# A change to a kernel

A Trainium2 kernel in Tile for eight cores. Each change is traced through the code before it is run; then its result is given, and at the end why.

## The inputs

From the reference program:

~~~python
kernel_name = 'mk_decoder_postln_d1_seqx_r4_5f543e'
~~~

The reference program's inputs, by name, type and shape, before any split over the cores:

~~~text
x: bfloat16 [4, 512, 512]
ctx_2048: bfloat16 [4, 512, 512]
L0_attn_Wq: bfloat16 [512, 512]
L0_attn_Wk: bfloat16 [512, 512]
L0_attn_Wv: bfloat16 [512, 512]
L0_attn_Wp: bfloat16 [512, 512]
L0_xattn_w: bfloat16 [512]
L0_xattn_u: bfloat16 [512]
L0_ffn_gate_w: bfloat16 [1408, 512]
L0_ffn_up_w: bfloat16 [1408, 512]
L0_ffn_down_w: bfloat16 [512, 1408]
L0_ffn_gate_s: bfloat16 [1408]
L0_ffn_up_s: bfloat16 [1408]
L0_ffn_down_s: bfloat16 [512]
~~~

## The kernel

This version passes the check below.

~~~python
import functools
from contextlib import ExitStack
import concourse.bass as bass
import concourse.tile as tile
from concourse import mybir
from concourse.libnrt import (
    TRN2_NUM_CORES_PER_NODE,
    PhysicalAddress,
    get_dma_mask_from_physical,
    logical_to_physical_core_id,
)
F32 = mybir.dt.float32
BF16 = mybir.dt.bfloat16
F16 = mybir.dt.float16
I16 = mybir.dt.int16
ALU = mybir.AluOpType
ACTF = mybir.ActivationFunctionType
AX = mybir.AxisListType
ET = mybir.EngineType
NODE = TRN2_NUM_CORES_PER_NODE
GROUP = [list(range(8))]
H16 = 1536.0
LN127 = 4.844187086458591
SQ32 = 5.656854249492381
EPS = 1e-5
EPSQ = EPS / 127.0
RSCALE = -0.6931471805599453 / 128.0
RBIAS = 0.6931471805599453 * (127.0 - 0.0430)
def input_shard_spec():
    batch = ("core_a", "core_b")
    return {
        "x": (batch, None, None),
        "ctx_2048": (batch, None, "hbm"),
        "L0_xattn_w": ("hbm",),
        "L0_xattn_u": ("hbm",),
        "L0_ffn_gate_w": ("hbm", batch),
        "L0_ffn_up_w": ("hbm", batch),
        "L0_ffn_down_w": (("core_a", "core_b", "hbm"), None),
        "L0_ffn_down_s": (("core_a", "core_b", "hbm"),),
    }
@functools.cache
def core_plan(node_id_4):
    phys_of = [logical_to_physical_core_id(lg, node_id_4, trn_type="TRN2") for lg in range(NODE)]
    progs = {}
    for lg, ps in enumerate(phys_of):
        progs[ps] = (lg % 8, phys_of[lg ^ 1], phys_of[lg - lg % 8])
    return tuple(progs[p] for p in range(NODE))
def engines_for(src, dst, count, taken=0):
    free = get_dma_mask_from_physical(src, dst) & ~taken
    mine = [e for e in range(16) if free >> e & 1][:count]
    assert len(mine) == count
    return sum(1 << e for e in mine)
def kernel(tc, ins, outs):
    nc = tc.nc
    out = outs[0]
    same = core_plan(0) == core_plan(1)
    st = ExitStack()
    sb = st.enter_context(tc.sbuf_pool(name="sb", bufs=1))
    wk = st.enter_context(tc.sbuf_pool(name="wk", bufs=2))
    ps = st.enter_context(tc.psum_pool(name="ps", bufs=1))
    def psml(dt=F32, n=512):
        return ps.tile([128, n], dt, tag="sml", bufs=2, name="psml")
    gT = sb.tile([128, 8, 704], BF16, name="gT")
    uT = sb.tile([128, 8, 704], BF16, name="uT")
    dT = sb.tile([128, 8, 704], BF16, name="dT")
    yall = [sb.tile([128, 2, 256], BF16, name=f"yall{g}") for g in range(2)]
    kbuf = sb.tile([128, 2, 512], F16, name="kbuf")
    yfull = sb.tile([128, 2, 2, 2, 128], BF16, name="yfull")
    fin = [sb.tile([128, 8, 512], BF16, name=f"fin{t}") for t in range(2)]
    cc = st.enter_context(
        tc.collective(
            replica_groups=GROUP,
            shared_outs=[x[:] for x in (gT, uT, dT, *yall, kbuf, yfull, *fin)],
            sems=15,
        )
    )
    early = tc.sbuf_pool(name="early", bufs=1)
    ea = early.__enter__()
    psearly = tc.psum_pool(name="psearly", bufs=1)
    pse = psearly.__enter__()
    def pqk():
        return pse.tile([128, 512], F32, tag="qk", bufs=4, name="pqk")
    def pw(dt=F32, n=512):
        return pse.tile([128, n], dt, tag="w", bufs=2, name="pw")
    xv = ins["x"][0].rearrange("(n p) c -> p n c", p=128)
    xt = ea.tile([128, 4, 512], BF16, name="xt")
    nc.sync.dma_start(out=xt[:, 0:2, :], in_=xv[:, 0:2, :])
    nc.sync.dma_start(out=xt[:, 2:4, :], in_=xv[:, 2:4, :])
    pid = nc.sync.partition_id()
    j = pid % 2
    W = {}
    for nm in ("Wq", "Wk", "Wv"):
        wv = ins["L0_attn_" + nm].rearrange("(n p) c -> p n c", p=128)
        t = ea.tile([128, 4, 512], BF16, name=nm)
        nc.sync.dma_start(out=t[:, 0:2, :], in_=wv[:, bass.ds(j * 2, 2), :])
        nc.sync.dma_start(out=t[:, 2:4, :], in_=wv[:, bass.ds(2 - j * 2, 2), :])
        W[nm] = t
    wp = sb.tile([128, 4, 512], BF16, name="wp")
    nc.sync.dma_start(out=wp[:], in_=ins["L0_attn_Wp"].rearrange("(n p) c -> p n c", p=128))
    W["Wp"] = wp
    gw = ea.tile([128, 2, 6, 128], BF16, name="gw")
    for i, nm in enumerate(("gate", "up")):
        src = ins[f"L0_ffn_{nm}_w"]
        nc.sync.dma_start(out=gw[:, i, 0:5, :], in_=src[0:640, :].rearrange("(n p) c -> p n c", p=128))
        nc.sync.dma_start(out=gw[0:64, i, 5, :], in_=src[640:704, :])
    dw = ea.tile([64, 1408], BF16, name="dw")
    nc.sync.dma_start(out=dw[:], in_=ins["L0_ffn_down_w"][:, :])
    dscol = sb.tile([64, 1], BF16, name="dscol")
    nc.sync.dma_start(out=dscol[:], in_=ins["L0_ffn_down_s"].rearrange("(p o) -> p o", o=1))
    srow = sb.tile([22, 128], BF16, name="srow")
    nc.sync.dma_start(out=srow[0:11, :], in_=ins["L0_ffn_gate_s"].rearrange("(n p) -> n p", p=128))
    nc.sync.dma_start(out=srow[11:22, :], in_=ins["L0_ffn_up_s"].rearrange("(n p) -> n p", p=128))
    wurow = sb.tile([4, 128], BF16, name="wurow")
    nc.sync.dma_start(out=wurow[0:2, :], in_=ins["L0_xattn_w"].rearrange("(n p) -> n p", p=128))
    nc.sync.dma_start(out=wurow[2:4, :], in_=ins["L0_xattn_u"].rearrange("(n p) -> n p", p=128))
    ctxt = ea.tile([128, 4, 256], BF16, name="ctxt")
    nc.sync.dma_start(out=ctxt[:], in_=ins["ctx_2048"][0].rearrange("(n p) c -> p n c", p=128))
    xown = sb.tile([128, 2, 512], BF16, name="xown")
    for t in range(2):
        nc.sync.dma_start(out=xown[:, t : t + 1, :], in_=xv[:, bass.ds(j + 2 * t, 1), :])
    st.enter_context(tc.manual_schedule(engines={ET.PE, ET.Activation, ET.DVE, ET.Pool}))
    def ident(dt, val, name):
        t = sb.tile([128, 128], dt, name=name)
        nc.gpsimd.memset(t[:], 0.0)
        nc.gpsimd.affine_select(
            out=t[:], in_=t[:], pattern=[[-1, 128]], compare_op=ALU.not_equal, fill=val, base=0, channel_multiplier=1
        )
        return t
    onesb = sb.tile([128, 128], BF16, name="onesb")
    nc.gpsimd.memset(onesb[:], 1.0)
    ones512 = ea.tile([128, 512], BF16, name="ones512")
    nc.gpsimd.memset(ones512[:], 1.0)
    idh = ident(F16, 1.0, "idh")
    idb = ident(BF16, 1.0, "idb")
    ones32 = sb.tile([128, 128], F32, name="ones32")
    nc.gpsimd.memset(ones32[:], 1.0)
    onesh = sb.tile([128, 1], F16, name="onesh")
    nc.gpsimd.memset(onesh[:], 1.0)
    cb = sb.tile([128, 3], F32, name="cb")
    for i, v in enumerate((-H16, -0.5, RBIAS)):
        nc.gpsimd.memset(cb[:, i : i + 1], v)
    c_nh, c_mhalf, c_rb = (cb[:, i : i + 1] for i in range(3))
    warm = sb.tile([128, 1], F32, name="warm")
    nc.scalar.activation(warm[:], cb[:, 1:2], ACTF.Exp)
    qk = sb.tile([128, 4, 2, 8, 64], BF16, name="qk")
    nc.gpsimd.memset(qk[:, :, :, :, 32:64], 0.0)
    nc.gpsimd.memset(qk[:, :, 1, :, 32:34], 1.0)
    vaug = sb.tile([128, 4, 8, 33], BF16, name="vaug")
    nc.gpsimd.memset(vaug[:], 0.0)
    neg128 = sb.tile([128, 128], BF16, name="neg128")
    nc.gpsimd.memset(neg128[:], -128.0)
    xs = sb.tile([128, 4], F32, name="xs")
    xa = sb.tile([128, 4], F32, name="xa")
    xq = ea.tile([128, 4, 512], F16, name="xq")
    xT = ea.tile([128, 4, 512], BF16, name="xT")
    def x_scale():
        for h2 in (slice(0, 2), slice(2, 4)):
            nc.vector.tensor_reduce(xs[:, h2], xt[:, h2, :], axis=AX.X, op=ALU.max, apply_absolute_value=True)
        nc.vector.tensor_scalar(xs[:], xs[:], EPS, None, op0=ALU.max)
        nc.vector.reciprocal(xa[:], xs[:])
        nc.vector.tensor_scalar(xa[:], xa[:], 127.0, None, op0=ALU.mult)
        for t in range(4):
            nc.vector.tensor_scalar(xq[:, t, :], xt[:, t, :], xa[:, t : t + 1], H16, op0=ALU.mult, op1=ALU.add)
    def x_transpose(t):
        pt = psml(F16, 512)
        for c in range(4):
            nc.tensor.transpose(pt[:, c * 128 : (c + 1) * 128], xq[:, t, c * 128 : (c + 1) * 128], idh[:])
        nc.scalar.activation(
            xT[:, :, t * 128 : (t + 1) * 128], pt[:].rearrange("p (c k) -> p c k", c=4), ACTF.Identity, bias=c_nh
        )
    wsum = sb.tile([128, 4], F32, name="wsum")
    ws = sb.tile([128, 4], F32, name="ws")
    wrs = sb.tile([128, 4], F32, name="wrs")
    wT = ea.tile([128, 4, 768], BF16, name="wT")
    wpT = sb.tile([128, 4, 512], BF16, name="wpT")
    c3 = [sb.tile([128, 4, 2 - i], F32, name=f"c3{i}") for i in range(2)]
    names = ("Wq", "Wk", "Wv", "Wp")
    tots = {}
    def wsum_act(i):
        scr = ea.tile([128, 2048], BF16, name="scr")
        nc.scalar.activation(
            scr[:], W[names[i]][:].rearrange("p a b -> p (a b)"), ACTF.Abs, accum_out=wsum[:, i : i + 1]
        )
    def wsum_act_end(i):
        p1 = pw()
        nc.tensor.matmul(p1[:, 0:1], lhsT=ones32[:], rhs=wsum[:, i : i + 1], start=True, stop=True)
        tots[i] = p1[:, 0:1]
        if i == 3:
            nc.scalar.copy(wrs[:, 3:4], p1[:, 0:1])
            tots[i] = wrs[:, 3:4]
    def wsum_and(i):
        wabs = ea.tile([128, 2048], BF16, name="wabs")
        flat = W[names[i]][:].rearrange("p a b -> p (a b)")
        nc.vector.tensor_scalar(wabs[:].bitcast(I16), flat.bitcast(I16), 0x7FFF, None, op0=ALU.bitwise_and)
        return wabs
    def wsum_mm(i, wabs):
        p1 = pw()
        for k in range(4):
            nc.tensor.matmul(p1[:], lhsT=onesb[:], rhs=wabs[:, k * 512 : (k + 1) * 512], start=k == 0, stop=k == 3)
        tots[i] = p1
    def wsum_pe_end(i):
        nc.vector.tensor_reduce(wsum[:, i : i + 1], tots[i][:], axis=AX.X, op=ALU.add)
        tots[i] = wsum[:, i : i + 1]
    def ternary(i, ntiles):
        one = slice(i, i + 1)
        nc.vector.tensor_scalar(ws[:, one], tots[i], 1.0 / (512 * 512), EPS, op0=ALU.mult, op1=ALU.max)
        nc.vector.reciprocal(wrs[:, one], ws[:, one])
        if i < 3:
            nc.vector.tensor_scalar(c3[i // 2][:, :, i % 2], xs[:], ws[:, one], 1.0 / 127.0**2, op0=ALU.mult, op1=ALU.mult)
        src = W[names[i]][:, 0:ntiles, :]
        if i == 3:
            ti, tw = src.bitcast(I16), src
        else:
            ti = ea.tile([128, 2, 512], I16, bufs=2, name="wi")[:]
            tw = ea.tile([128, 2, 512], BF16, bufs=2, name="tw")[:]
        nc.vector.tensor_scalar(ti, src, wrs[:, one], 1.0, op0=ALU.mult, op1=ALU.min)
        nc.vector.tensor_scalar(tw, ti, -1.0, None, op0=ALU.max)
        return tw
    def w_transpose(i, tw):
        pt = pw(BF16, 1024)
        pv = pt[:].rearrange("p (c o) -> p c o", c=4)
        for c in range(4):
            for o in range(2):
                nc.tensor.transpose(pv[:, c, o * 128 : (o + 1) * 128], tw[:, o, c * 128 : (c + 1) * 128], idb[:])
        if i == 1:
            nc.scalar.copy(wT[:, 0:2, 256:512], pv[:, 0:2, :])
            return lambda: nc.vector.tensor_copy(wT[:, 2:4, 256:512], pv[:, 2:4, :])
        nc.scalar.copy(wT[:, :, i * 256 : (i + 1) * 256], pv)
    def wp_transpose(tw, cp):
        pt = psml(BF16, 1024)
        pv = pt[:].rearrange("p (c o) -> p c o", c=2)
        for c in range(2):
            for o in range(4):
                cs = slice((2 * cp + c) * 128, (2 * cp + c + 1) * 128)
                nc.tensor.transpose(pv[:, c, o * 128 : (o + 1) * 128], tw[:, o, cs], idb[:])
        nc.vector.tensor_copy(wpT[:, 2 * cp : 2 * cp + 2, :], pv)
    qT = sb.tile([128, 4, 512], BF16, name="qT")
    kT = sb.tile([128, 4, 512], BF16, name="kT")
    pv_of = {}
    def head_scales(m, tp, lo, nw_, tag):
        n = 8 * nw_
        cbc = c3[lo // 2][:, 2 * tp : 2 * tp + 2, :].rearrange("p t w -> p (t w)").unsqueeze(2)
        cbc = cbc.to_broadcast([128, 2 * nw_, 8])
        d, rm, a = (wk.tile([128, 2, n], F32, name=x + tag) for x in ("d", "rm", "a"))
        v = {x: y[:].rearrange("p t (w h) -> p (t w) h", w=nw_) for x, y in (("m", m), ("d", d), ("rm", rm), ("a", a))}
        return a, d, [
            lambda: nc.vector.tensor_tensor(v["d"], v["m"], cbc, op=ALU.mult),
            lambda: nc.vector.tensor_scalar(d[:], d[:], EPSQ, None, op0=ALU.max),
            lambda: nc.vector.reciprocal(rm[:], d[:]),
            lambda: nc.vector.scalar_tensor_tensor(v["a"], v["rm"], 127.0, cbc, op0=ALU.mult, op1=ALU.mult),
        ]
    def qk_mm(t):
        sp = pqk()
        for c in range(4):
            nc.tensor.matmul(
                sp[:], lhsT=xT[:, c, t * 128 : (t + 1) * 128], rhs=wT[:, c, 0:512], start=c == 0, stop=c == 3
            )
        return sp
    def qk_max(m, sp, k):
        nc.vector.tensor_reduce(
            m[:, k, :], sp[:].rearrange("p (h d) -> p h d", d=32), axis=AX.X, op=ALU.max, apply_absolute_value=True
        )
    tis = {}
    def qk_round(t, sp, a):
        tis[t] = ea.tile([128, 16, 32], I16, bufs=4, name="ti")
        nc.vector.tensor_tensor(
            tis[t][:], sp[:].rearrange("p (h d) -> p h d", d=32),
            a[:, t % 2, :].unsqueeze(2).to_broadcast([128, 16, 32]), op=ALU.mult,
        )
    def qk_deq(t, w, d, eng):
        hh = slice(8 * w, 8 * w + 8)
        eng.tensor_tensor(
            qk[:, t, w, :, 0:32], tis[t][:, hh, :], d[:, t % 2, hh].unsqueeze(2).to_broadcast([128, 8, 32]),
            op=ALU.mult,
        )
    def qk_transpose(t, w):
        dst = (qT, kT)[w]
        pt = psml(BF16, 512)
        for hp in range(4):
            nc.tensor.transpose(
                pt[:, hp * 128 : (hp + 1) * 128],
                qk[:, t, w, 2 * hp : 2 * hp + 2, :].rearrange("p h d -> p (h d)"), idb[:],
            )
        nc.scalar.copy(dst[:, :, t * 128 : (t + 1) * 128], pt[:].rearrange("p (i k) -> p i k", i=4))
    vss = [ea.tile([128, 2, 8, 32], F32, name=f"vs{tp}") for tp in range(2)]
    def v_mm(tp):
        sp = pw()
        for t in range(2):
            for c in range(4):
                nc.tensor.matmul(
                    sp[:, t * 256 : (t + 1) * 256], lhsT=xT[:, c, (2 * tp + t) * 128 : (2 * tp + t + 1) * 128],
                    rhs=wT[:, c, 512:768], start=c == 0, stop=c == 3,
                )
        nc.scalar.copy(vss[tp][:].rearrange("p t h d -> p (t h d)"), sp[:])
    def v_quant(tp):
        m = wk.tile([128, 2, 8], F32, name="mv")
        a, d, steps = head_scales(m, tp, 2, 1, "v")
        def finish():
            tv = ea.tile([128, 2, 8, 32], I16, name="tv")
            nc.gpsimd.tensor_tensor(tv[:], vss[tp][:], a[:].unsqueeze(3).to_broadcast([128, 2, 8, 32]), op=ALU.mult)
            nc.gpsimd.tensor_tensor(
                vaug[:, 2 * tp : 2 * tp + 2, :, 0:32], tv[:], d[:].unsqueeze(3).to_broadcast([128, 2, 8, 32]),
                op=ALU.mult,
            )
        return [
            lambda: nc.vector.tensor_reduce(m[:], vss[tp][:], axis=AX.X, op=ALU.max, apply_absolute_value=True),
            *steps, finish,
        ]
    mine = [ea.tile([128, 704], BF16, name=f"mine{i}") for i in range(3)]
    mps = {}
    def ffn_weights(i):
        if i < 2:
            pt = psml(BF16, 1024)
            for n in range(6):
                rows = 128 if n < 5 else 64
                nc.tensor.transpose(pt[:, n * 128 : n * 128 + rows], gw[0:rows, i, n, :], idb[0:rows, 0:rows])
            mps[i] = [(pt, 0, 704)]
        else:
            dscf = sb.tile([64, 1], F32, name="dscf")
            nc.gpsimd.tensor_copy(dscf[:], dscol[:])
            dsdiag = sb.tile([64, 64], BF16, name="dsdiag")
            nc.gpsimd.tensor_tensor(dsdiag[:], idb[0:64, 0:64], dscf[:].to_broadcast([64, 64]), op=ALU.mult)
            mps[i] = []
            for lo, hi in ((0, 6), (6, 11)):
                pt = psml(F32, 512)
                for n in range(lo, hi):
                    nc.tensor.matmul(
                        pt[:, (n - lo) * 64 : (n - lo + 1) * 64], lhsT=dw[:, n * 128 : (n + 1) * 128], rhs=dsdiag[:],
                        start=True, stop=True,
                    )
                mps[i].append((pt, lo * 64, hi * 64))
    def ffn_copy(i):
        for pt, lo, hi in mps[i]:
            nc.scalar.copy(mine[i][:, lo:hi], pt[:, 0 : hi - lo])
    def ffn_bcast(i):
        dst = (gT, uT, dT)[i]
        inc = cc.remote_dma_broadcast_einops(dst[:], mine[i][:], remote_sem=cc.sems[i], repeat="R p f -> S p R f")
        cc.wait_inc(cc.sems[i], inc, acquire=[dst[:]])
    scol = sb.tile([128, 22], F32, name="scol")
    wu = sb.tile([128, 4], F32, name="wu")
    nw = sb.tile([128, 2], F32, name="nw")
    vT = sb.tile([128, 2, 512], BF16, name="vT")
    def small_prep():
        pt = psml(BF16, 1024)
        nc.tensor.transpose(pt[:, 0:22], srow[:], idb[0:22, 0:22])
        nc.tensor.transpose(pt[:, 32:36], wurow[:], idb[0:4, 0:4])
        nc.scalar.copy(scol[:], pt[:, 0:22])
        nc.scalar.copy(wu[:], pt[:, 32:36])
        nc.gpsimd.tensor_scalar(nw[:], wu[:, 0:2], -1.0, 0.0, op0=ALU.mult, op1=ALU.add)
        pt = psml(BF16, 1024)
        for c in range(2):
            for t in range(4):
                nc.tensor.transpose(
                    pt[:, c * 512 + t * 128 : c * 512 + (t + 1) * 128], ctxt[:, t, c * 128 : (c + 1) * 128], idb[:]
                )
        nc.scalar.copy(vT[:].rearrange("p c t -> p (c t)"), pt[:])
    def pmx(dt=F32, n=1024):
        return psl.tile([128, n], dt, tag="mx", bufs=2, name="pmx")
    def pst(dt=F32, n=512):
        return psl.tile([128, n], dt, tag="st", bufs=2, name="pst")
    def arms(engines=(ET.Pool,)):
        for arm in tc.SwitchCoreId(list(engines), n=NODE if same else 4 * NODE):
            yield arm.pa.phys, core_plan(arm.node_id_4 & 1 if not same else 0)[arm.pa.phys]
    def xfer(dst_phys, mask, sem, src, dst):
        pa = PhysicalAddress.from_phys(dst_phys)
        return bass.RemoteDMATransfer(
            dma_engine_mask=mask, srcs=[src], dsts=[bass.Dst(dst, rid=pa.rid, pnc=pa.pnc, write_sem=sem.sem)],
            alu_op=bass.HOSTGEN_ALU_COPY,
        )
    yd = sb.tile([128, 4, 256], BF16, name="yd")
    yT = sb.tile([128, 2, 512], BF16, name="yT")
    qTm = sb.tile([128, 4, 512], BF16, name="qTm")
    hs = (slice(0, 64), slice(64, 128))
    nms = {}
    small = []
    def run_small(n=1):
        for _ in range(min(n, len(small))):
            small.pop(0)()
    sps_of = {}
    def s_mm(i, times=1):
        hp, t = divmod(i, 4)
        sps_of[i] = pmx()
        for i_ in [0, 1] * times:
            nc.tensor.matmul(
                sps_of[i][:, i_ * 512 : (i_ + 1) * 512], lhsT=qT[hs[i_], hp, t * 128 : (t + 1) * 128],
                rhs=kT[hs[i_], hp, :], start=True, stop=True,
            )
    def max_step(i):
        hp, t = divmod(i, 4)
        if t == 0:
            nms[hp] = wk.tile([128, 2, 4], F32, name="nm")
        nc.vector.tensor_reduce(
            nms[hp][:, :, t], sps_of[i][:].rearrange("p (i k) -> p i k", i=2), axis=AX.X, op=ALU.max, negate=True
        )
    def max_end(hp):
        nm = nms[hp]
        mv = qk[:, :, 0, 2 * hp : 2 * hp + 2, :].rearrange("p t i d -> p i t d")
        nc.vector.tensor_scalar(mv[:, :, :, 32], nm[:], LN127 * SQ32, None, op0=ALU.add)
        run_small()
        nc.vector.scalar_tensor_tensor(
            mv[:, :, :, 33], nm[:], LN127 * SQ32, mv[:, :, :, 32], op0=ALU.add, op1=ALU.subtract
        )
        pt = psml(BF16, 512)
        for t in range(4):
            nc.tensor.transpose(
                pt[:, t * 128 : (t + 1) * 128], qk[:, t, 0, 2 * hp : 2 * hp + 2, :].rearrange("p h d -> p (h d)"),
                idb[:],
            )
        nc.scalar.copy(qTm[:, hp, :], pt[:])
    def st_step(hp, kt):
        e = wk.tile([128, 2, 512], F16, tag="e", bufs=8, name="e")
        sps = [pst() for _ in hs]
        for i in range(2):
            nc.tensor.matmul(
                sps[i][:], lhsT=kT[hs[i], hp, kt * 128 : (kt + 1) * 128], rhs=qTm[hs[i], hp, :], start=True, stop=True
            )
        for i in range(2):
            nc.scalar.activation(e[:, i, :], sps[i][:], ACTF.Exp, scale=1.0 / SQ32)
        r = wk.tile([128, 2, 512], BF16, tag="r", bufs=8, name="r")
        eng = nc.vector if hp == 3 else nc.gpsimd
        eng.tensor_scalar(r[:], e[:], 1.0, 128.0, op0=ALU.mult, op1=ALU.add)
        return e, r
    def pv_step(hp, kt, e, r, yp):
        y4 = yp[:, 0:264].rearrange("p (t i e) -> p t i e", t=4, i=2)
        va = vaug[:, kt, 2 * hp : 2 * hp + 2, :].rearrange("p i e -> p (i e)")
        nc.tensor.matmul(
            yp[:, 0:264].rearrange("p (t f) -> p t f", t=4), lhsT=neg128[:],
            rhs=va.unsqueeze(1).to_broadcast([128, 4, 66]), start=kt == 0, stop=False, skip_group_check=True,
        )
        for t in range(4):
            for i in range(2):
                nc.tensor.matmul(
                    y4[:, t, i, :], lhsT=r[:, i, t * 128 : (t + 1) * 128], rhs=vaug[:, kt, 2 * hp + i, :],
                    start=False, stop=False, skip_group_check=True,
                )
                nc.tensor.matmul(
                    y4[:, t, i, 32:33], lhsT=e[:, i, t * 128 : (t + 1) * 128], rhs=onesh[:],
                    start=False, stop=kt == 3, skip_group_check=True,
                )
    def y_end(hp, yp):
        if hp == 3:
            ys = yp[:, 0:264].rearrange("p (a e) -> p a e", e=33)
        else:
            ys = wk.tile([128, 8, 33], F32, name="ys")
            nc.scalar.copy(ys[:].rearrange("p a e -> p (a e)"), yp[:, 0:264])
        m, thr, d, rm, rsum, dd = (wk.tile([128, 8], F32, name="y" + x) for x in ("m", "thr", "d", "rm", "rsum", "dd"))
        eng = nc.vector if hp >= 2 else nc.gpsimd
        def scale():
            yi = wk.tile([128, 8, 32], I16, name="yi")
            eng.tensor_tensor(yi[:], ys[:, :, 0:32], rm[:].unsqueeze(2).to_broadcast([128, 8, 32]), op=ALU.mult)
            eng.tensor_tensor(
                yd[:, :, 64 * hp : 64 * hp + 64].rearrange("p t (i d) -> p t i d", i=2),
                yi[:].rearrange("p (t i) d -> p t i d", i=2),
                dd[:].rearrange("p (t i) -> p t i", i=2).unsqueeze(3).to_broadcast([128, 4, 2, 32]), op=ALU.mult,
            )
        small.extend([
            lambda: nc.vector.tensor_reduce(m[:], ys[:, :, 0:32], axis=AX.X, op=ALU.max, apply_absolute_value=True),
            lambda: nc.vector.tensor_scalar(thr[:], ys[:, :, 32], EPSQ, None, op0=ALU.mult),
            lambda: nc.vector.scalar_tensor_tensor(d[:], m[:], 1.0 / 127.0, thr[:], op0=ALU.mult, op1=ALU.max),
            lambda: nc.vector.reciprocal(rsum[:], ys[:, :, 32]),
            lambda: nc.vector.reciprocal(rm[:], d[:]),
            lambda: (nc.vector.tensor_tensor(dd[:], d[:], rsum[:], op=ALU.mult), scale()),
        ])
    def y_send(g):
        pt = psml(BF16, 512)
        for t in range(4):
            nc.tensor.transpose(pt[:, t * 128 : (t + 1) * 128], yd[:, t, g * 128 : (g + 1) * 128], idb[:])
        (nc.scalar.copy if g else nc.vector.tensor_copy)(
            yT[:, g, :].rearrange("p (o t k) -> p t o k", o=2, t=2), pt[:].rearrange("p (t o k) -> p t o k", o=2, t=2)
        )
        for me, (rank, mate, root) in arms():
            jj = rank % 2
            m1 = engines_for(me, me, 8)
            m2 = engines_for(me, mate, 8, m1)
            cc.remote_dma_fused([
                xfer(me, m1, cc.sems[3 + g], yT[:, g, 256 * jj : 256 * jj + 256], yall[g][:, jj, :]),
                xfer(mate, m2, cc.sems[3 + g], yT[:, g, 256 - 256 * jj : 512 - 256 * jj], yall[g][:, jj, :]),
            ])
        cc.wait_inc(cc.sems[3 + g], 16, acquire=[yall[g][:]])
    def pe_warm(n, rhs, buf=None):
        pt = (buf or pst)()
        for _ in range(n):
            nc.tensor.matmul(pt[:, 0:512], lhsT=idb[:], rhs=rhs, start=True, stop=True)
    def pe_early(n):
        pt = pqk()
        for _ in range(n):
            nc.tensor.matmul(pt[:], lhsT=onesb[:], rhs=ones512[:], start=True, stop=True)
    pe_early(11)
    x_scale()
    wsum_act(0)
    wand = wsum_and(1)
    x_transpose(0)
    x_transpose(1)
    wsum_act_end(0)
    wsum_mm(1, wand)
    x_transpose(2)
    x_transpose(3)
    twq = ternary(0, 2)
    w_transpose(0, twq)
    pe_early(2)
    wsum_pe_end(1)
    twk = ternary(1, 2)
    wand = wsum_and(2)
    half_copy = w_transpose(1, twk)
    half_copy()
    wsum_act(3)
    wsum_mm(2, wand)
    sps = [qk_mm(t) for t in range(2)]
    wsum_pe_end(2)
    twv = ternary(2, 2)
    w_transpose(2, twv)
    sps += [qk_mm(t) for t in range(2, 4)]
    ms = [wk.tile([128, 2, 16], F32, name="mqk") for _ in range(2)]
    h0 = head_scales(ms[0], 0, 0, 2, "qk")
    h1 = head_scales(ms[1], 1, 0, 2, "qk")
    qk_max(ms[0], sps[0], 0)
    qk_max(ms[0], sps[1], 1)
    h0[2][0]()
    qk_max(ms[1], sps[2], 0)
    h0[2][1]()
    h0[2][2]()
    qk_max(ms[1], sps[3], 1)
    h0[2][3]()
    h1[2][0]()
    qk_round(0, sps[0], h0[0])
    h1[2][1]()
    qk_round(1, sps[1], h0[0])
    h1[2][2]()
    qk_deq(0, 1, h0[1], nc.gpsimd)
    qk_deq(1, 1, h0[1], nc.gpsimd)
    qk_deq(0, 0, h0[1], nc.gpsimd)
    h1[2][3]()
    qk_deq(1, 0, h0[1], nc.gpsimd)
    wsum_act_end(3)
    v_mm(0)
    v_mm(1)
    ffn_weights(0)
    ffn_copy(0)
    qk_transpose(0, 1)
    qk_transpose(0, 0)
    qk_transpose(1, 1)
    qk_transpose(1, 0)
    qk_round(2, sps[2], h1[0])
    qk_round(3, sps[3], h1[0])
    psearly.__exit__(None, None, None)
    psl_ctx = tc.psum_pool(name="pslate", bufs=1, reuse_waits="tile")
    psl = psl_ctx.__enter__()
    qk_deq(2, 1, h1[1], nc.gpsimd)
    qk_deq(3, 1, h1[1], nc.vector)
    qk_deq(2, 0, h1[1], nc.gpsimd)
    qk_deq(3, 0, h1[1], nc.gpsimd)
    qk_transpose(2, 1)
    qk_transpose(3, 1)
    vq = [v_quant(tp) for tp in range(2)]
    vq[0].pop(0)()
    vq[1].pop(0)()
    s_mm(0, 2)
    max_step(0)
    s_mm(1, 2)
    qk_transpose(2, 0)
    qk_transpose(3, 0)
    small.extend(f for pair in zip(*vq) for f in pair)
    ffn_weights(1)
    ffn_copy(1)
    run_small(4)
    s_mm(2)
    max_step(1)
    ffn_weights(2)
    ffn_copy(2)
    run_small(4)
    ffn_bcast(0)
    s_mm(3, 2)
    max_step(2)
    run_small(9)
    ffn_bcast(1)
    ffn_bcast(2)
    s_mm(4, 2)
    max_step(3)
    s_mm(5, 2)
    max_end(0)
    pend = []
    yps = {}
    def pv_next():
        h, k, e, r = pend.pop(0)
        if k == 0:
            yps[h] = psml(F32, 512)
        pv_step(h, k, e, r, yps[h])
        if k == 3:
            y_end(h, yps[h])
    for hp in range(4):
        for kt in range(4):
            i = 4 * hp + kt
            er = st_step(hp, kt)
            if i + 6 < 16:
                s_mm(i + 6, 2 if hp == 0 else 1)
            if hp < 3:
                max_step(i + 4)
            run_small(2 if hp < 3 else 9)
            pend.append((hp, kt, *er))
            if len(pend) > 2:
                pv_next()
            if hp == 3:
                run_small(9)
            if hp == 3 and kt < 2:
                wp_transpose(twp, kt)
            if hp == 3 and kt == 1:
                y_send(0)
            if hp == 3:
                pe_warm(1, qT[:, 0, :], pmx)
            if hp == 1 and kt == 2:
                small_prep()
        if hp < 3:
            max_end(hp + 1)
            if hp == 2:
                run_small(9)
                twp = ternary(3, 4)
                pe_warm(4, qT[:, 0, :], pmx)
    while pend:
        pv_next()
    run_small(9)
    pe_warm(1, qT[:, 0, :])
    pps = [pmx()[:, 0:512] for _ in range(2)]
    def wp_mm(g, t):
        for h in range(2):
            nc.tensor.matmul(
                pps[t], lhsT=yall[g][:, h, t * 128 : (t + 1) * 128], rhs=wpT[:, 2 * h + g, :],
                start=(g, h) == (0, 0), stop=(g, h) == (1, 1),
            )
    for t in range(2):
        wp_mm(0, t)
    y_send(1)
    pe_warm(3, wp[:, 0, :])
    for t in range(2):
        wp_mm(1, t)
    early.__exit__(None, None, None)
    la = st.enter_context(tc.sbuf_pool(name="late", bufs=2, reuse_waits="tile"))
    NM = -1.0 / 512
    def ln_stats(z):
        s6, mv = wk.tile([128, 6], F32, name="s6"), wk.tile([128, 2], F32, name="mv2")
        nc.vector.bn_stats(s6[:], z)
        nc.vector.bn_aggr(mv[:], s6[:])
        nc.vector.tensor_scalar(mv[:, 1:2], mv[:, 1:2], EPS, None, op0=ALU.add)
        rstd = wk.tile([128, 1], F32, name="rstd")
        nc.gpsimd.tensor_tensor(rstd[:], mv[:, 1:2], c_mhalf, op=ALU.pow)
        return mv, rstd
    def ln_apply(o, z, st_):
        nc.vector.tensor_scalar(o, z, st_[0][:, 0:1], st_[1][:], op0=ALU.subtract, op1=ALU.mult)
    o = la.tile([128, 2, 513], F16, bufs=1, name="o")
    p = la.tile([128, 2, 513], BF16, bufs=1, name="p")
    q = la.tile([128, 2, 513], F16, bufs=1, name="q")
    nc.gpsimd.memset(o[:, :, 0:1], -30000.0)
    nc.gpsimd.memset(p[:, :, 0:1], 0.0)
    nc.gpsimd.memset(q[:, :, 0:1], 0.0)
    x1 = la.tile([128, 2, 512], F16, bufs=1, name="x1")
    x1T = la.tile([128, 2, 4, 128], F16, bufs=1, name="x1T")
    wpt = wk.tile([128, 1], F32, name="wpt")
    nc.vector.tensor_scalar(wpt[:], wrs[:, 3:4], EPS, None, op0=ALU.mult)
    def attn_scale(t):
        m, a = wk.tile([128, 1], F32, name="pm"), wk.tile([128, 1], F32, name="pa")
        nc.vector.tensor_reduce(m[:], pps[t], axis=AX.X, op=ALU.max, apply_absolute_value=True)
        nc.vector.tensor_scalar(m[:], m[:], wpt[:], 1.0 / 127.0, op0=ALU.max, op1=ALU.mult)
        nc.vector.reciprocal(a[:], m[:])
        u = la.tile([128, 512], I16, name="pu")
        if t == 0:
            nc.vector.tensor_scalar(u[:], pps[t], a[:], None, op0=ALU.mult)
        else:
            nc.scalar.activation(u[:], pps[t], ACTF.Copy, scale=a[:])
        nc.vector.tensor_scalar(m[:], m[:], ws[:, 3:4], None, op0=ALU.mult)
        return u, m
    def ln1_stats(t, u, m):
        z = la.tile([128, 512], F32, name="z")
        nc.vector.scalar_tensor_tensor(z[:], u[:], m[:], xown[:, t, :], op0=ALU.mult, op1=ALU.add)
        return z, ln_stats(z[:])
    z1 = ln1_stats(0, *attn_scale(0))
    um1 = attn_scale(1)
    for t in range(2):
        if t == 1:
            z1 = ln1_stats(1, *um1)
        ts = slice(t * 128, (t + 1) * 128)
        ln_apply(x1[:, t, :], z1[0][:], z1[1])
        pt = psml(F16, 1024)
        for c in range(4):
            nc.tensor.transpose(pt[:, c * 128 : (c + 1) * 128], x1[:, t, c * 128 : (c + 1) * 128], idh[:])
        nc.scalar.copy(x1T[:, t], pt[:, 0:512].rearrange("p (c k) -> p c k", c=4))
        for me, (rank, mate, root) in arms():
            jj = rank % 2
            tr, taken = [], 0
            for dst, ch in ((me, jj), (mate, 1 - jj)):
                for c in range(2):
                    mask = engines_for(me, dst, 4, taken)
                    taken |= mask
                    tr.append(xfer(
                        dst, mask, cc.sems[5 + t], x1T[:, t, 2 * ch + c, :],
                        kbuf[:, c, (2 * t + jj) * 128 : (2 * t + jj + 1) * 128],
                    ))
            cc.remote_dma_fused(tr)
        cc.wait_inc(cc.sems[5 + t], 16, acquire=[kbuf[:, :, t * 256 : (t + 1) * 256]])
    ysc = la.tile([128, 2, 2, 2, 128], BF16, bufs=1, name="ysc")
    den = la.tile([128, 2, 512], BF16, bufs=1, name="den")
    rden = la.tile([128, 2, 512], BF16, bufs=1, name="rden")
    corr = la.tile([128, 2, 512], F16, bufs=1, name="corr")
    num = la.tile([128, 2, 512], BF16, bufs=1, name="num")
    fe, ae, re, fv, ev = (la.tile([128, 2, 512], BF16, bufs=1, name=n) for n in ("fe", "ae", "re", "fv", "ev"))
    def tsl(th, by=0):
        return slice(256 * th + by, 256 * th + 256 + by)
    def scan_from(x, c, th, first):
        return first if th == 0 else x[:, c, 256:257]
    def wkv_o(th, c):
        w_c = wu[:, c : c + 1]
        nc.vector.tensor_tensor_scan(
            o[:, c, tsl(th, 1)], w_c.to_broadcast([128, 256]), kbuf[:, c, tsl(th)], scan_from(o, c, th, -1e38),
            op0=ALU.add, op1=ALU.max,
        )
    def wkv_a(th, c):
        tt = tsl(th)
        u_c, nw_c = wu[:, 2 + c : 3 + c], nw[:, c : c + 1]
        d, f, r, a = (la.tile([128, 256], F16, name=n) for n in ("wd", "wf", "wr", "wa"))
        nc.vector.tensor_tensor(d[:], kbuf[:, c, tt], o[:, c, tt], op=ALU.subtract)
        nc.vector.tensor_scalar(f[:], d[:], nw_c, 0.0, op0=ALU.add, op1=ALU.min)
        nc.vector.tensor_scalar(r[:], d[:], u_c, 40.0, op0=ALU.add, op1=ALU.min)
        nc.scalar.activation(a[:], d[:], ACTF.Relu, bias=nw_c)
        nc.scalar.activation(fe[:, c, tt], f[:], ACTF.Exp)
        nc.scalar.activation(ae[:, c, tt], a[:], ACTF.Exp, scale=-1.0)
        nc.scalar.activation(re[:, c, tt], r[:], ACTF.Exp)
        nc.gpsimd.tensor_tensor(fv[:, c, tt], fe[:, c, tt], vT[:, c, tt], op=ALU.mult)
    def wkv_ev(th):
        tt = tsl(th)
        for c in range(2):
            nc.gpsimd.tensor_tensor(ev[:, c, tt], re[:, c, tt], vT[:, c, tt], op=ALU.mult)
    def wkv_q(th, c):
        tt = tsl(th)
        nc.vector.tensor_tensor_scan(
            q[:, c, tsl(th, 1)], ae[:, c, tt], fe[:, c, tt], scan_from(q, c, th, 0.0), op0=ALU.mult, op1=ALU.add
        )
    def wkv_den(th):
        tt = tsl(th)
        nc.vector.tensor_tensor(den[:, :, tt], re[:, :, tt], q[:, :, tt], op=ALU.add)
        nc.scalar.activation(rden[:, :, tt], den[:].bitcast(I16)[:, :, tt], ACTF.Exp, scale=RSCALE, bias=c_rb)
    def wkv_corr(th):
        tt = tsl(th)
        nc.vector.tensor_tensor(corr[:, :, tt], den[:, :, tt], rden[:, :, tt], op=ALU.mult)
        if th == 0:
            nc.scalar.activation(corr[:, :, tt], corr[:, :, tt], ACTF.Copy, scale=-1.0, bias=2.0)
        else:
            nc.vector.tensor_scalar(corr[:, :, tt], corr[:, :, tt], -1.0, 2.0, op0=ALU.mult, op1=ALU.add)
    def wkv_p(th, c):
        tt = tsl(th)
        nc.vector.tensor_tensor_scan(
            p[:, c, tsl(th, 1)], ae[:, c, tt], fv[:, c, tt], scan_from(p, c, th, 0.0), op0=ALU.mult, op1=ALU.add
        )
    def wkv_num(th):
        tt = tsl(th)
        nc.vector.tensor_tensor(num[:, :, tt], ev[:, :, tt], p[:, :, tt], op=ALU.add)
        nc.vector.tensor_tensor(num[:, :, tt], num[:, :, tt], rden[:, :, tt], op=ALU.mult)
    def wkv_y(th):
        for c in range(2):
            nc.vector.tensor_tensor(
                ysc[:, th, :, c, :], num[:, c, tsl(th)].rearrange("p (o k) -> p o k", o=2),
                corr[:, c, tsl(th)].rearrange("p (o k) -> p o k", o=2), op=ALU.mult,
            )
        for me, (rank, mate, root) in arms():
            jj = rank % 2
            m1 = engines_for(me, me, 8)
            m2 = engines_for(me, mate, 8, m1)
            sem = cc.sems[(7, 12)[th]]
            cc.remote_dma_fused([
                xfer(me, m1, sem, ysc[:, th, jj], yfull[:, th, jj, :, :]),
                xfer(mate, m2, sem, ysc[:, th, 1 - jj], yfull[:, th, jj, :, :]),
            ])
        cc.wait_inc(cc.sems[(7, 12)[th]], 16, acquire=[yfull[:, th]])
    x2 = la.tile([128, 2, 512], F16, bufs=1, name="x2")
    x2T = la.tile([128, 4, 256], F16, bufs=1, name="x2T")
    pts, ln2 = {}, {}
    def x1_back(t):
        pts[t] = psml(F32, 512)
        for c in range(4):
            nc.tensor.matmul(
                pts[t][:, c * 128 : (c + 1) * 128], lhsT=x1T[:, t, c, :], rhs=idh[:], start=c == 0, stop=False,
                skip_group_check=True,
            )
    def y_back(t):
        for c in range(4):
            nc.tensor.matmul(
                pts[t][:, c * 128 : (c + 1) * 128], lhsT=yfull[:, t, c // 2, c % 2, :], rhs=idb[:], start=False,
                stop=c == 3, skip_group_check=True,
            )
    def ln2_stats(t):
        ln2[t] = ln_stats(pts[t][:])
    def ln2_apply(t):
        ln_apply(x2[:, t, :], pts[t][:], ln2[t])
    def x2_transpose(t):
        pt = psml(F16, 1024)
        for c in range(4):
            nc.tensor.transpose(pt[:, c * 128 : (c + 1) * 128], x2[:, t, c * 128 : (c + 1) * 128], idh[:])
        nc.scalar.copy(x2T[:, :, t * 128 : (t + 1) * 128], pt[:, 0:512].rearrange("p (c k) -> p c k", c=4))
    for c in range(2):
        wkv_o(0, c)
        wkv_a(0, c)
    wkv_ev(0)
    wkv_q(0, 0)
    wkv_q(0, 1)
    wkv_den(0)
    wkv_p(0, 0)
    wkv_corr(0)
    wkv_p(0, 1)
    wkv_num(0)
    wkv_y(0)
    wkv_o(1, 0)
    wkv_a(1, 0)
    wkv_o(1, 1)
    x1_back(0)
    pe_warm(8, x1T[:, 0])
    y_back(0)
    pe_warm(8, x1T[:, 0])
    ln2_stats(0)
    wkv_a(1, 1)
    wkv_q(1, 0)
    ln2_apply(0)
    x2_transpose(0)
    wkv_q(1, 1)
    wkv_den(1)
    nc.scalar.activation(warm[:], cb[:, 1:2], ACTF.Silu)
    wkv_ev(1)
    wkv_p(1, 0)
    wkv_p(1, 1)
    wkv_corr(1)
    wkv_num(1)
    wkv_y(1)
    psl_ctx.__exit__(None, None, None)
    psf = st.enter_context(tc.psum_pool(name="psffn", bufs=1, reuse_waits="tile"))
    hdn = la.tile([128, 2, 11, 128], BF16, bufs=1, name="hdn")
    ofin = la.tile([128, 2, 512], BF16, bufs=1, name="ofin")
    gTf = gT[:].rearrange("p r f -> p (r f)")
    uTf = uT[:].rearrange("p r f -> p (r f)")
    dT4 = dT[:].rearrange("p r (n h) -> p n r h", h=64)
    ov = out.rearrange("b (t h p) c -> p b t h c", h=2, t=2)
    pos = {}
    def gate_up(t, n):
        pg = psf.tile([128, 512], F32, tag="g", bufs=5, name="pg")
        for wt, off in ((gTf, 0), (uTf, 128)):
            for c in range(4):
                nc.tensor.matmul(
                    pg[:, off : off + 128], lhsT=wt[:, c * 1408 + n * 128 : c * 1408 + (n + 1) * 128],
                    rhs=x2T[:, c, t * 128 : (t + 1) * 128], start=c == 0, stop=c == 3,
                )
        return pg
    def gated(t, n, pg):
        sg = la.tile([128, 128], F32, name="sg")
        nc.scalar.activation(sg[:], pg[:, 0:128], ACTF.Silu, scale=scol[:, n : n + 1])
        nc.vector.scalar_tensor_tensor(
            hdn[:, t, n, :], pg[:, 128:256], scol[:, 11 + n : 12 + n], sg[:], op0=ALU.mult, op1=ALU.mult
        )
    def down(t, n):
        if n == 0:
            pos[t] = psf.tile([128, 512], F32, tag="pos", bufs=1, name="pos") if t == 0 else psml(F32, 512)
            for c in range(4):
                nc.tensor.matmul(
                    pos[t][:, c * 128 : (c + 1) * 128], lhsT=x2T[:, c, t * 128 : (t + 1) * 128], rhs=idh[:],
                    start=c == 0, stop=False, skip_group_check=True,
                )
        nc.tensor.matmul(
            pos[t][:].rearrange("p (r h) -> p r h", r=8), lhsT=hdn[:, t, n, :], rhs=dT4[:, n],
            start=False, stop=n == 10, skip_group_check=True,
        )
    ends = {}
    def finish(t):
        nh = 1 + t
        w = 512 // nh
        for hh in range(nh):
            cs = slice(hh * w, hh * w + w)
            ln_apply(ofin[:, t, cs], pos[t][:, cs], ends[t])
        for me, (rank, mate, root) in arms((ET.Pool, ET.SP)):
            mask = engines_for(me, root, 8)
            for hh in range(nh):
                cs = slice(hh * w, hh * w + w)
                sem = cc.sems[8 + 2 * t + rank // 4 + 3 * hh]
                cc.remote_dma_fused([xfer(root, mask, sem, ofin[:, t, cs], fin[t][:, rank, cs])])
            for hh in range(nh if rank == 0 else 0):
                cs = slice(hh * w, hh * w + w)
                for half in range(2):
                    h4 = slice(4 * half, 4 * half + 4)
                    cc.wait_inc(cc.sems[8 + 2 * t + half + 3 * hh], 32, acquire=[fin[t][:, h4, cs]])
                    for r in range(4 * half, 4 * half + 4, 2):
                        nc.sync.dma_start(out=ov[:, r // 2, t, :, cs], in_=fin[t][:, r : r + 2, cs])
    gates, downs = [], []
    def ffn_step(lag):
        if len(gates) > lag:
            gated(*gates[0])
            downs.append(gates.pop(0)[0:2])
        if len(downs) > 2:
            down(*downs.pop(0))
    def ffn_gate(t, n):
        gates.append((t, n, gate_up(t, n)))
    for n in range(11):
        ffn_gate(0, n)
        if n >= 2:
            ffn_step(2)
        if n == 5:
            x1_back(1)
            y_back(1)
            ln2_stats(1)
        if n == 7:
            ln2_apply(1)
        if n == 9:
            x2_transpose(1)
    for n in range(11):
        ffn_step(0)
        ffn_gate(1, n)
        if n == 4:
            ends[0] = ln_stats(pos[0][:])
        if n == 6:
            finish(0)
    while gates:
        ffn_step(0)
    while downs:
        down(*downs.pop(0))
    ends[1] = ln_stats(pos[1][:])
    finish(1)
    st.close()
~~~

## The check

Each version is built for the chip and then run in the instruction-level simulator with its race detector on. The run must end, and the outputs must be finite and agree with the reference within bounds. A version can fail by a data race, a semaphore race, a deadlock, NaN or inf, wrong values, a read of memory that it has not written, or a refusal by the build. The simulator fills memory that was never written with NaN and refuses most reads of bytes that still belong to an earlier tile. Tile gives a tile its slot at its first write; tiles of one tag take their slots in the order in which the code first writes them, while other ready work may be reordered; a deadlock over slots is found when the kernel is built. The race detector takes semaphore waits and drains, with what follows from them, as order. Queue order serves between TensorE's matmuls and transposes, except in the row-tile case below; on another engine it does not order a compute instruction's write after an earlier compute instruction's read, whatever the distance. It also counts as data races, when nothing orders them, two engines on one PSUM bank and 32-partition quadrant, reads included; two matmuls from different row tiles of one tiling mode into one bank and quadrant; and two Pool instructions in which different Q7 cores both read or both write the same 16 partitions, the cores being counted from each operand's start partition. A wait on an engine's compute instruction covers its earlier compute instructions. Most reads of SBUF or PSUM bytes last written under another tensor's name are refused, padding included.

## Change 1, to the kernel above

~~~diff
--- before.py
+++ after.py
@@ -227,8 +227,8 @@
             return lambda: nc.vector.tensor_copy(wT[:, 2:4, 256:512], pv[:, 2:4, :])
         nc.scalar.copy(wT[:, :, i * 256 : (i + 1) * 256], pv)
     def wp_transpose(tw, cp):
-        pt = psml(BF16, 1024)
-        pv = pt[:].rearrange("p (c o) -> p c o", c=2)
+        pt = pmx(BF16, 2048)
+        pv = pt[:, 0:1024].rearrange("p (c o) -> p c o", c=2)
         for c in range(2):
             for o in range(4):
                 cs = slice((2 * cp + c) * 128, (2 * cp + c + 1) * 128)
@@ -308,6 +308,10 @@
         ]
     mine = [ea.tile([128, 704], BF16, name=f"mine{i}") for i in range(3)]
     mps = {}
+    dscf = sb.tile([64, 1], F32, name="dscf")
+    nc.gpsimd.tensor_copy(dscf[:], dscol[:])
+    dsdiag = sb.tile([64, 64], BF16, name="dsdiag")
+    nc.gpsimd.tensor_tensor(dsdiag[:], idb[0:64, 0:64], dscf[:].to_broadcast([64, 64]), op=ALU.mult)
     def ffn_weights(i):
         if i < 2:
             pt = psml(BF16, 1024)
@@ -316,10 +320,6 @@
                 nc.tensor.transpose(pt[:, n * 128 : n * 128 + rows], gw[0:rows, i, n, :], idb[0:rows, 0:rows])
             mps[i] = [(pt, 0, 704)]
         else:
-            dscf = sb.tile([64, 1], F32, name="dscf")
-            nc.gpsimd.tensor_copy(dscf[:], dscol[:])
-            dsdiag = sb.tile([64, 64], BF16, name="dsdiag")
-            nc.gpsimd.tensor_tensor(dsdiag[:], idb[0:64, 0:64], dscf[:].to_broadcast([64, 64]), op=ALU.mult)
             mps[i] = []
             for lo, hi in ((0, 6), (6, 11)):
                 pt = psml(F32, 512)
@@ -372,7 +372,7 @@
     qTm = sb.tile([128, 4, 512], BF16, name="qTm")
     hs = (slice(0, 64), slice(64, 128))
     nms = {}
-    small = []
+    small, later = [], []
     def run_small(n=1):
         for _ in range(min(n, len(small))):
             small.pop(0)()
@@ -400,6 +400,7 @@
         nc.vector.scalar_tensor_tensor(
             mv[:, :, :, 33], nm[:], LN127 * SQ32, mv[:, :, :, 32], op0=ALU.add, op1=ALU.subtract
         )
+    def max_back(hp):
         pt = psml(BF16, 512)
         for t in range(4):
             nc.tensor.transpose(
@@ -453,7 +454,7 @@
                 yi[:].rearrange("p (t i) d -> p t i d", i=2),
                 dd[:].rearrange("p (t i) -> p t i", i=2).unsqueeze(3).to_broadcast([128, 4, 2, 32]), op=ALU.mult,
             )
-        small.extend([
+        later.append([
             lambda: nc.vector.tensor_reduce(m[:], ys[:, :, 0:32], axis=AX.X, op=ALU.max, apply_absolute_value=True),
             lambda: nc.vector.tensor_scalar(thr[:], ys[:, :, 32], EPSQ, None, op0=ALU.mult),
             lambda: nc.vector.scalar_tensor_tensor(d[:], m[:], 1.0 / 127.0, thr[:], op0=ALU.mult, op1=ALU.max),
@@ -462,11 +463,11 @@
             lambda: (nc.vector.tensor_tensor(dd[:], d[:], rsum[:], op=ALU.mult), scale()),
         ])
     def y_send(g):
-        pt = psml(BF16, 512)
+        pt = (pst(BF16, 1024) if g else pmx(BF16, 2048))[:, 0:512]
         for t in range(4):
             nc.tensor.transpose(pt[:, t * 128 : (t + 1) * 128], yd[:, t, g * 128 : (g + 1) * 128], idb[:])
         (nc.scalar.copy if g else nc.vector.tensor_copy)(
-            yT[:, g, :].rearrange("p (o t k) -> p t o k", o=2, t=2), pt[:].rearrange("p (t o k) -> p t o k", o=2, t=2)
+            yT[:, g, :].rearrange("p (o t k) -> p t o k", o=2, t=2), pt.rearrange("p (t o k) -> p t o k", o=2, t=2)
         )
         for me, (rank, mate, root) in arms():
             jj = rank % 2
@@ -530,16 +531,12 @@
     qk_deq(1, 1, h0[1], nc.gpsimd)
     qk_deq(0, 0, h0[1], nc.gpsimd)
     h1[2][3]()
-    qk_deq(1, 0, h0[1], nc.gpsimd)
     wsum_act_end(3)
     v_mm(0)
     v_mm(1)
-    ffn_weights(0)
-    ffn_copy(0)
     qk_transpose(0, 1)
+    qk_transpose(1, 1)
     qk_transpose(0, 0)
-    qk_transpose(1, 1)
-    qk_transpose(1, 0)
     qk_round(2, sps[2], h1[0])
     qk_round(3, sps[3], h1[0])
     psearly.__exit__(None, None, None)
@@ -547,6 +544,7 @@
     psl = psl_ctx.__enter__()
     qk_deq(2, 1, h1[1], nc.gpsimd)
     qk_deq(3, 1, h1[1], nc.vector)
+    qk_deq(1, 0, h0[1], nc.gpsimd)
     qk_deq(2, 0, h1[1], nc.gpsimd)
     qk_deq(3, 0, h1[1], nc.gpsimd)
     qk_transpose(2, 1)
@@ -554,30 +552,38 @@
     vq = [v_quant(tp) for tp in range(2)]
     vq[0].pop(0)()
     vq[1].pop(0)()
+    qk_transpose(1, 0)
     s_mm(0, 2)
     max_step(0)
     s_mm(1, 2)
     qk_transpose(2, 0)
     qk_transpose(3, 0)
     small.extend(f for pair in zip(*vq) for f in pair)
-    ffn_weights(1)
-    ffn_copy(1)
     run_small(4)
     s_mm(2)
     max_step(1)
+    ffn_weights(0)
+    ffn_copy(0)
+    run_small(4)
+    s_mm(3)
+    max_step(2)
+    ffn_weights(1)
+    ffn_copy(1)
+    run_small(9)
+    s_mm(4)
     ffn_weights(2)
     ffn_copy(2)
-    run_small(4)
     ffn_bcast(0)
-    s_mm(3, 2)
-    max_step(2)
-    run_small(9)
     ffn_bcast(1)
     ffn_bcast(2)
-    s_mm(4, 2)
     max_step(3)
+    max_end(0)
     s_mm(5, 2)
-    max_end(0)
+    max_back(0)
+    small_prep()
+    max_step(4)
+    s_mm(6, 2)
+    max_step(5)
     pend = []
     yps = {}
     def pv_next():
@@ -587,36 +593,35 @@
         pv_step(h, k, e, r, yps[h])
         if k == 3:
             y_end(h, yps[h])
-    for hp in range(4):
-        for kt in range(4):
-            i = 4 * hp + kt
-            er = st_step(hp, kt)
-            if i + 6 < 16:
-                s_mm(i + 6, 2 if hp == 0 else 1)
-            if hp < 3:
-                max_step(i + 4)
-            run_small(2 if hp < 3 else 9)
-            pend.append((hp, kt, *er))
-            if len(pend) > 2:
-                pv_next()
-            if hp == 3:
-                run_small(9)
-            if hp == 3 and kt < 2:
-                wp_transpose(twp, kt)
-            if hp == 3 and kt == 1:
-                y_send(0)
-            if hp == 3:
-                pe_warm(1, qT[:, 0, :], pmx)
-            if hp == 1 and kt == 2:
-                small_prep()
-        if hp < 3:
+    for i in range(16):
+        hp, kt = divmod(i, 4)
+        er = st_step(hp, kt)
+        if i + 7 < 16:
+            s_mm(i + 7, 2 if hp == 0 else 1)
+        if i + 6 < 16:
+            max_step(i + 6)
+        if kt == 1 and hp < 3:
             max_end(hp + 1)
-            if hp == 2:
-                run_small(9)
-                twp = ternary(3, 4)
-                pe_warm(4, qT[:, 0, :], pmx)
+        if kt == 2 and hp < 3:
+            max_back(hp + 1)
+        if i == 10:
+            run_small(9)
+            twp = ternary(3, 4)
+        run_small(2 if hp < 3 else 9)
+        pend.append((hp, kt, *er))
+        if len(pend) > 2:
+            pv_next()
+        if later and (kt == 3 or i > 9):
+            small.extend(later.pop(0))
+        if hp == 3:
+            run_small(9)
+        if i in (12, 13):
+            wp_transpose(twp, i - 12)
+        if i == 13:
+            y_send(0)
     while pend:
         pv_next()
+    small.extend(later.pop(0))
     run_small(9)
     pe_warm(1, qT[:, 0, :])
     pps = [pmx()[:, 0:512] for _ in range(2)]
~~~

### Trace

1. Hunks in order.
   - `wp_transpose`: tile moves from tag "sml" to `pmx(BF16, 2048)`, tag "mx".
   - `dscf`/`dsdiag`: their two Pool instructions move ahead of all the compute calls.
   - `later` list added; `max_end` split, its transposes and `qTm` copy becoming `max_back`.
   - `y_end` appends its six lambdas to `later`.
   - `y_send`: tile is `pst(BF16, 1024)` for g=1, `pmx(BF16, 2048)` for g=0.
   - Prologue: `qk_deq(1, 0)`, `qk_transpose(1, 0)`, the three FFN blocks and `small_prep` move; `max_step` runs further ahead.
   - Main loop: flattened to i in 0..15, distances 7 and 6, warm-up matmuls removed.

2. PSUM sizes. `pmx` in F32 with n=1024 takes 4096 bytes, two banks; BF16 with 2048 takes the same. The late phase holds sml 2 + mx 4 + st 2 = 8 banks, the eight that the Trainium skill's PSUM page gives, as before. `wp_transpose` fills columns 0:1024 BF16, exactly bank 0 of its slot, and `pv` reads only those 2×4×128 columns. `y_send` writes and reads 512. No padding is read, and BF16 output matches BF16 input for a PE transpose.

3. Moved `dsdiag`. Who writes its inputs? `dscol` comes from a sync DMA already issued, `idb` from Pool's earlier `ident`. Could Pool stall for ever on that DMA? The sync loads in front of it wait for no Pool result, so it is only a delay. Both operands start at partition 0, so each Q7 core keeps its own partitions. `ffn_weights(2)` reads `dsdiag` much later. Closed.

4. The q/k order. Is `qk_transpose(1, 0)` still behind `qk_deq(1, 0)`? The deq now follows `qk_deq(3, 1, ...)`; the transpose follows the `vq` pops, later in the text. It reads `tis[1]` (four "ti" buffers, four tiles) and `h0[1]` (two buffers, h0 and h1), both still held. `qk_transpose(0, 0)` and `(1, 1)` have their deqs above. `s_mm(0, 2)` reads all 512 columns of kT for hp 0, whose parts 2 and 3 are transposed before it; `s_mm(1, 2)` needs `qk_transpose(1, 0)`, placed just above `s_mm(0, 2)`; `s_mm(2)` comes after `qk_transpose(2, 0)`. Columns 32:34 of q are altered first by `max_end(0)`, after `qk_transpose(3, 0)`, so the plain q transposes still see zeros.

5. Slots of "mx". Does any `s_mm` need a slot whose reader stands later? s0, max0, s1, s2, max1, s3 (takes s1's, read by max1), max2, s4 (s2's), max3, s5 (s3's), max4, s6 (s4's), max5. Loop: i=0 s7 takes s5's, max6; i=1 s8 takes s6's, max7; i=8 s15 takes s13's, read by max13 at i=7, then max14; i=9 max15. Next come wp0 (i=12), wp1, `y_send(0)` (both i=13), and the two `pps`. Each predecessor two places back has been read: wp0 by its DVE copy before `y_send(0)`, wp1 by its copy before pps[0], `y_send(0)` by DVE before pps[1]. No cycle.

6. Slots of "sml". `ffn_weights(0)`, `(1)`, and the two tiles of `(2)` are copied at once; max_back(0) and the two `small_prep` tiles likewise. Then i=2: max_back(1), then yps0; y_end(0) copies it at i=5. i=6: max_back(2), yps1 to i=9. i=10: max_back(3), yps2 to i=13. i=14: yps3, read directly until the final `run_small(9)`; the next sml tile comes in LN1. At most two live.

7. Max rows. Is each `max_end` behind its four `max_step`s? max_end(0) follows max3; max_end(1) at i=1 follows max7; max_end(2) at i=5 follows max11; max_end(3) at i=9 follows max15. `max_back` at i=2, 6, 10 precedes `st_step` of that hp at i=4, 8, 12. "nm" has two buffers: nms[2] is written at i=2, after max_end(0); nms[3] at i=6, after max_end(1). The order holds.

8. The two lists. The `vq` pairs leave 10 lambdas: 4+4+9 run them all before `pv_step` reads `vaug`. `later` gains y0 at i=5, y1 at i=9, y2 at i=13, y3 after the loop. Pops: i=7 takes y0; i=9 has kt=1 and fails i>9; i=10 takes y1; i=13 takes y2; the last line takes y3 from a list of one. y0's six run as 2 at i=8, 1 in max_end(3) plus 2 at i=9, 1 at i=10. y1 runs 2 at i=11 and the rest at i=12. y2 runs whole at i=13.

9. Do the sends see complete `yd`? `y_send(0)` at i=13 needs hp 0 and 1, finished by i=12. `y_send(1)` needs hp 2 and 3, after the final `run_small(9)`. "ys" with two buffers: ys2 is written at i=13, its predecessor ys0 last read at i=10. The statistic tiles rotate in the same order. No missing piece.

10. Accumulation. `first_mm` clears a whole bank over its quadrants, by the Trainium skill's PSUM page. `y_send(1)` transposes while pps groups are open, yet it sits in an "st" bank and pps in bank 0 of the two "mx" slots. yps3 is open during i=14 on; no other sml tile touches its bank. The open groups keep their bits.

11. Row tiles and engines. `s_mm` heads 0 and 1 still write separate banks. A slot passes on only after DVE's `max_step`, or ACT's Exp for "st", which covers the matmuls before it. The unread `pe_warm(1, qT)` tile and `y_send(1)` take alternate "st" slots, both full-array. `small_prep` reads `ctxt` while `early` is still open; `scol`, `wu`, `nw` and `vT` have no earlier user. `e` and `r` with 8 buffers hold three live. Remote sends keep their order, semaphores and counts.

12. Weighing. Every moved write still stands before its reads, every slot's last reader before its next writer, and dependencies on tiles are tracked. The riskiest new access is `y_send(0)` reading `yd` after the deferred lists; it is closed by `if later and (kt == 3 or i > 9):` popping y1 at i=10 and `run_small(9)` at i=12. The forecast is a pass.

Verdict before the run: it passes the check (chance of passing: 88 in 100).

### Result

The version passed the check.

## Why change 1 passed

A near version deadlocked:

~~~text
concourse.bass_interp.DeadlockException: Deadlock detected!
Tile pmx_1705 (needed by I-1706, InstMatmult from kernel.py::467) is waiting for a slot of tag 'mx' of pool 'pslate' (bufs=2); all of that tag's slots are held by pmx_1699, pmx_1700.
If the tiles on a line above must be live at the same time, raise bufs= for their tag or give some of them another tag.
Core 0, ins I-1707, InstMatmult from kernel.py::467 deadlocked waiting for instruction I-1706, InstMatmult from kernel.py::467 to start in instruction I-1707
Core 0, ins I-1708, InstMatmult from kernel.py::467 deadlocked waiting for instruction I-1707, InstMatmult from kernel.py::467 to start in instruction I-1708
[cut]
~~~

From that version to this one (the hunks that bear on the fault; 6 others are left out):

~~~diff
--- before.py
+++ after.py
@@ -463,5 +464,5 @@
         ])
     def y_send(g):
-        pt = pmx(BF16, 2048)[:, 0:512]
+        pt = (pst(BF16, 1024) if g else pmx(BF16, 2048))[:, 0:512]
         for t in range(4):
             nc.tensor.transpose(pt[:, t * 128 : (t + 1) * 128], yd[:, t, g * 128 : (g + 1) * 128], idb[:])
~~~

The place most likely to break is `y_send(1)`. It runs while both `pps` tiles hold the two slots of tag "mx": `wp_mm(0, t)` has written them, and each stays live until `attn_scale` reads it, after `wp_mm(1, t)`. Those matmuls read `yall[1]`, which `cc.wait_inc` names in `acquire=`: the call itself holds no engine, but the reads wait for the count of 16 that the `y_send(1)` transfers of this core and its mate deliver.

`pt = (pst(BF16, 1024) if g else pmx(BF16, 2048))[:, 0:512]` gives the g=1 tile a slot of tag "st". Earlier "st" tiles are read by Exp, and the unread `pe_warm` tile ends with its matmul, so that slot comes free. For g=0, "mx" is safe: no `pps` exists yet and `wp_transpose` has its copies.

The near version had `pt = pmx(BF16, 2048)[:, 0:512]` for both. Its message has `pmx_1705`, needed by a matmul at `kernel.py::467`, waiting with the slots held by `pmx_1699` and `pmx_1700`. By the hunk header that line is the transpose in `y_send`; the holders are the two `pps`: when `y_send(1)` runs they are the only live "mx" tiles, and the four numbers between `pmx_1700` and `pmx_1705` fit the four matmuls of `wp_mm(0, t)`. The rule, from the message and the code: a third live tile of a two-slot tag waits for ever if releasing each of the two holders needs that tile's result, as it does for both `pps` here. The kernel before the change used `psml` there.

On a chip. No chip run of this version is shown, and a pass in the simulator leaves that open.

The trace in hindsight. The forecast was right. Step 5 walked the "mx" order through `pps` and found each predecessor read; steps 1, 10 and 11 placed the g=1 tile in "st". Together these close the slot wait, but no step stated the loop from `yall[1]` through `wp_mm(1, t)` to the slots of `pps`; step 10 asked only about bits in banks. Step 12 named the deferred `yd` lists as the riskiest access, while the near run points to the slot of `y_send(1)`. The pass settles for the simulator the deferred lists, the "nm" and "ys" rotations and the moved `dsdiag`.

To carry over. When a tile moves to another PSUM tag, list the tiles of that tag still live at its first write, and check whether releasing any of them depends on the moved tile's own result, including through a remote transfer.
